# A change to a kernel

A Trainium2 kernel in raw Bass. Each change is traced through the code before it is run; then its result is given, and at the end why.

## The inputs

From the reference program:

~~~python
kernel_name = 'mk_decoder_preln_d2_seqx_r8_6e50c3'
~~~

The reference program's inputs, by name, type and shape:

~~~text
x: float32 [2, 256, 512]
ctx_4096: float32 [2, 512, 512]
L0_attn_wq: float32 [512, 512]
L0_attn_wk: float32 [512, 16]
L0_attn_wv: float32 [512, 16]
L0_attn_wo: float32 [512, 512]
L0_xattn_x1_scale: float32 [1]
L0_xattn_x1_zp: float32 [1]
L0_xattn_x2_scale: float32 [1]
L0_xattn_x2_zp: float32 [1]
L0_ffn_W_base: float32 [512, 512]
L0_ffn_b_base: float32 [512]
L0_ffn_W_router: float32 [8, 512]
L0_ffn_A: float32 [8, 16, 512]
L0_ffn_B: float32 [8, 512, 16]
L1_attn_wq: float32 [512, 512]
L1_attn_bq: float32 [512]
L1_attn_wk: float32 [512, 512]
L1_attn_bk: float32 [512]
L1_attn_wv: float32 [512, 512]
L1_attn_bv: float32 [512]
L1_attn_wl: float32 [512, 512]
L1_attn_bl: float32 [512]
L1_xattn_Wq: float32 [1536, 512]
L1_xattn_Wk: float32 [384, 512]
L1_xattn_Wv: float32 [384, 512]
L1_xattn_Wo: float32 [512, 1536]
L1_ffn_W_org: float32 [512, 512]
L1_ffn_lora_down: float32 [8, 512, 64]
L1_ffn_lora_up: float32 [8, 64, 512]
L1_ffn_lora_keys: float32 [8, 128]
L1_ffn_Wq: float32 [128, 512]
~~~

## The kernel

This version passes the check below. Parts that the changes do not touch are left out, as marked.

~~~python
from contextlib import ExitStack
import math
import concourse.bass as bass
from concourse import mybir
F32 = mybir.dt.float32
F32R = mybir.dt.float32r
BF16 = mybir.dt.bfloat16
ALU = mybir.AluOpType
ACT = mybir.ActivationFunctionType
AX = mybir.AxisListType.X
D = 512
B = 2
T = 256
P = 128
NI = T // P
C = D // P
NH, HD = 32, 16
NG = P // 4
KV, GQ, XD = 4, 4, 96
CTX = 512
SX = CTX + T
E0, R0 = 8, 16
E1, R1 = 8, 64
EPS = 1e-5
BIG = 2.0 ** 100
ROUND = 12582912.0
PAIRS1 = [(0, 0), (0, 1), (0, 2), (1, 0), (1, 1), (2, 0)]
ROWS1 = 4 + 16 * len(PAIRS1)
SX_SCALE = 1.0 / math.sqrt(XD)
ITEMS = [("wq0", 4, 512, 0), ("wkv0", 4, 32, 1), ("ctxn0", 4, 512, None), ("ctxn1", 4, 512, None), ("wo0", 4, 512, 2),
# ... lines 31 to 35 left out
LOW_ON_VECTOR = ("wq0", "wk1")
ITEM = {name: k for k, (name, _, _, _) in enumerate(ITEMS)}
SCHEDULE = [("norm", 0, 0), ("turn", 0, 0), ("w", "wq0"), ("norm", 0, 1), ("w", "wkv0"), ("consts",), ("qkv0", 0), ("turn", 0, 1), ("qkv0", 1),
# ... lines 39 to 47 left out
UNITS4 = [(kv, b) for kv in range(KV) for b in range(B)]
# ... lines 49 to 75 left out
def program(nc, dram, out, counts, schedule):
    found, total, sems = {}, {}, {}
    ctx = ExitStack()
    def semaphore(kind):
        if kind not in sems:
            sems[kind] = ctx.enter_context(nc.semaphore(kind))
        return sems[kind]
    def ev(kind, *key, by=1):
        total[kind] = total.get(kind, 0) + by
        found[(kind, *key)] = total[kind]
        return semaphore(kind), by
    def on(kind, *key):
        return semaphore(kind), counts.get((kind, *key), 1)
    def so_far(kind):
        return semaphore(kind), total[kind]
    place, banks_of = {}, {}
    def bank(pe, ring, key, *drains):
        n = banks_of.get(id(ring), 0)
        banks_of[id(ring)] = n + 1
        tile, readers = ring[n % len(ring)]
        for reader in readers:
            pe.wait_ge(*on(*reader))
        readers[:] = drains
        place[key] = tile
        return tile
    with ctx:
        def sb(name, shape, dt=F32):
            return ctx.enter_context(nc.sbuf_tensor(name, shape, dt))
        X = sb("X", [P, B * NI, D])
        H = sb("H", [P, NI, D])
        HH = sb("HH", [P, B, C, T], F32R)
        HL = sb("HL", [P, B, C, T], F32R)
        STK = sb("STK", [P, 16384], F32R)
        STAGE = [sb(f"stage{n}", [P, 2048]) for n in range(2)]
        WH = [sb(f"WH{n}", [P, 2048], F32R) for n in range(3)]
        WL = [sb(f"WL{n}", [P, 2048], F32R) for n in range(3)]
        PT = [sb(f"PT{n}", [P, 1536]) for n in range(2)]
        VX = sb("VX", [P, 5184])
        SG = sb("SG", [P, 2048], F32R)
        ON = sb("ON", [P, 1024])
# ... lines 116 to 118 left out
        MT = sb("MT", [NH, T], F32R)
        MX = sb("MX", [P, B, NI, NH])
        DIAG = sb("DIAG", [P, 2, 512], BF16)
# ... lines 122 to 143 left out
        ringA = [(ctx.enter_context(nc.psum_tensor(f"psA{n}", [P, 512], F32)), []) for n in range(5)]
        ringB = [(ctx.enter_context(nc.psum_tensor(f"psB{n}", [P, 512], F32)), []) for n in range(3)]
        def q2n(b):
            return VX[:, b * 1024:(b + 1) * 1024].bitcast(BF16).rearrange("p (c n) -> p c n", c=C)
        def corr(b):
            return VX[:, 2048 + b * 512:2560 + b * 512]
        bias0 = VX[:, 3072:3584]
        def q1t(b):
            return VX[:, 3584 + b * 512:4096 + b * 512].bitcast(BF16).rearrange("p (c t) -> p c t", c=C)
        q1n = VX[:, 4608:5120].bitcast(BF16).rearrange("p (i n) -> p i n", i=NI)
        VP = VX[:, 0:NG * 17].rearrange("p (g d) -> p g d", d=17)
        OTS = VX[:, 1088:1088 + 4096].rearrange("p (h t) -> p h t", t=P)
        def vx(b):
            return VX[:, b * 2328:(b + 1) * 2328].rearrange("p (s k d) -> p s k d", s=6, k=KV)
        def qs0(b):
            return STK[:, b * 8192:(b + 1) * 8192].rearrange("p (h t) -> p h t", h=NH)
        def st1(u, what):
            o = (u % 3) * 8192 + what * 4096
            return STK[:, :].bitcast(BF16)[:, o:o + 4096].rearrange("p (h t) -> p h t", h=NH)
        def group(u, what, rows, g):
            o = (u % 3) * 8192 + what * 4096 + g
            return STK[:, :].bitcast(BF16)[rows, o:o + 32 * 127 + 1:32]
        v1 = STK[0:HD, 12288:16384].bitcast(F32)
        def kx(b, half):
            o = b * 6144 + half * 3072
            return STK[:, o:o + 3072].rearrange("p (k s) -> p k s", k=KV)
        def qx(n, half):
            o = 12288 + (n % 2) * 2048 + half * 1024
            return STK[:, o:o + 1024].rearrange("p (h t) -> p h t", h=GQ)
        sg4 = SG[:, :].rearrange("p (s m t) -> p s m t", s=2, m=C)
# ... lines 174 to 176 left out
        def sent0(g):
            return ON[g % 2 * 32:g % 2 * 32 + 2 * HD, :].rearrange("p (h t) -> p h t", h=4)
        def item(name):
            _, r, c, slot = ITEMS[ITEM[name]]
            return tuple(w[slot][:, 0:r * c].rearrange("p (r c) -> p r c", r=r) for w in (WH, WL))
        def plain(ap):
            return ap.bitcast(F32)
        last_use = {"wq0": ("p_v0", 1), "wkv0": ("p_v0", 1), "wo0": ("p_y", "out0", 1, 1), "wbase": ("p_y", "ffn0", 1, 1),
                    "wexp": ("p_g0", 1), "wexpb": ("p_y", "ffn0", 1, 1), "wq1": ("p_q1", 1, 0, 1), "wk1": ("p_q1", 1, 1, 1),
                    "wv1": ("p_q1", 1, 2, 1), "wxk": ("p_kx", "kvlat", 1, 3), "wxv": ("p_vx", "kvlat", 1, 1),
                    "ctxt0": ("p_vx", "kvctx", 0, 3), "ctxt1": ("p_vx", "kvctx", 1, 3)}
        for kv in range(KV):
            last_use[f"wxq{kv}"] = ("p_q4", kv, 1, 1)
            last_use[f"wxo{kv}"] = ("p_y", "out4", kv, 1, 1)
        scratch0 = nc.dram_tensor("scratch0", (B, 2, D, T), F32, kind="Internal").ap()
        scratch1 = nc.dram_tensor("scratch1", (B, 2, 3, NI, HD, NH // C, C * P), BF16, kind="Internal").ap()
        scratch1v = nc.dram_tensor("scratch1v", (B, NI, HD, NH // C, C * P), F32, kind="Internal").ap()
        scratch3 = nc.dram_tensor("scratch3", (B, 2, D, T), F32, kind="Internal").ap()
        scratch2 = nc.dram_tensor("scratch2", (B * NI, D, P), F32, kind="Internal").ap()
# ... lines 196 to 204 left out
        def _(pe):
            def split_mm(o, sh, sl, mh, ml, first, last):
                pe.matmul(o, sh, mh, start=first, stop=False)
                pe.matmul(o, sh, ml, start=False, stop=False)
                return pe.matmul(o, sl, mh, start=False, stop=last)
# ... lines 210 to 224 left out
            def scores1(pe, u, g4):
                if g4 == 0:
                    pe.wait_ge(*on(f"d_l1_{u % 3}", u))
                t = bank(pe, ringA, ("s1", u, g4), ("m1", u, g4))
                for j in range(4):
                    g = 4 * g4 + j
                    last = pe.matmul(t[:, j * P:(j + 1) * P], group(u, 0, slice(0, 4 + HD), g), group(u, 1, slice(0, 4 + HD), g), start=True, stop=True)
                last.then_inc(*ev("p_s1", u, g4))
            def turn1(pe, u):
                pe.wait_ge(*on("d_v1", u))
                t = bank(pe, ringA, ("v1", u), ("vp", u))
                for g in range(NG):
                    last = pe.transpose(t[:, g * HD:(g + 1) * HD], v1[:, g:g + 32 * 127 + 1:32], ident[0:HD, 0:HD])
                last.then_inc(*ev("p_v1", u))
            def scores4(pe, kv, b, n):
                i, h, j = n // 8, n // 2 % 4, n % 2
                if n == 0:
                    pe.wait_ge(*on("q4_low", kv, b, 1))
                    pe.wait_ge(*on("kx_low", "kvlat", b, KV - 1))
                t = bank(pe, ringA, ("s4", kv, b, n), ("m4", kv, b, n))
                pe.matmul(t[:, 0:384], qx(2 * kv + b, 0)[0:XD, h, i * P:(i + 1) * P], kx(b, 0)[0:XD, kv, j * 384:(j + 1) * 384],
                          start=True, stop=True).then_inc(*ev("p_s4", kv, b, n))
            def values0(pe, b, g):
                pt = PT[g % 2]
                pe.wait_ge(*on("e0", b, g, 2))
                for j in range(2):
                    t = bank(pe, ringB, ("o0", b, g, j), ("on0", b, g, j))
                    tv = t[0:2 * HD, :].rearrange("p (h q) -> p h q", h=2)
                    late = pt[:, 1024 + j * T:1024 + (j + 1) * T].rearrange("p (h q) -> p h q", h=2)
                    pe.matmul(t[0:2 * HD, :], V0[:, b, 0, :], pt[:, j * 512:(j + 1) * 512], start=True, stop=False, skip_group_check=True)
                    pe.matmul(tv[:, :, P:T], V0[:, b, 1, :], late, start=False, stop=True, skip_group_check=True).then_inc(*ev("p_o0", b, g, j))
            pe.wait_ge(*on("ident"))
            for step in schedule:
# ... lines 258 to 442 left out
                elif what in ("kvctx", "kvlat"):
# ... lines 444 to 448 left out
                    else:
                        pe.wait_ge(*on("h_low", 4, b, NI - 1))
                        xh, xl = HH[:, b, :, :], HL[:, b, :, :]
                        n, tiles = T, 2
                    pe.wait_ge(*on("split", "wxk"))
                    wh, wl = item("wxk")
                    for kv in range(KV):
                        t = bank(pe, ringA, (what, b, kv), ("kx_low", what, b, kv))
                        for c in range(C):
                            last = split_mm(t[0:XD, 0:n], wh[:, c, kv * XD:(kv + 1) * XD], wl[:, c, kv * XD:(kv + 1) * XD],
                                            xh[:, c, :], xl[:, c, :], c == 0, c == C - 1)
                        last.then_inc(*ev("p_kx", what, b, kv))
                    pe.wait_ge(*on("split", "wxv"))
                    wh, wl = item("wxv")
                    for st in range(tiles):
                        t = bank(pe, ringA, (what, "v", b, st), ("vx", what, b, st))
                        for c in range(C):
                            last = split_mm(t[:, 0:KV * XD], xh[:, c, st * P:(st + 1) * P], xl[:, c, st * P:(st + 1) * P],
                                            wh[:, c, :], wl[:, c, :], c == 0, c == C - 1)
                        last.then_inc(*ev("p_vx", what, b, st))
                elif what == "q4":
                    kv, b, j = k
                    pe.wait_ge(*on("split", f"wxq{kv}"))
                    pe.wait_ge(*on("h_low", 4, b, NI - 1))
                    wh, wl = item(f"wxq{kv}")
                    t = bank(pe, ringA, ("q4", kv, b, j), ("q4_low", kv, b, j))
                    for h in range(2):
                        f = (2 * j + h) * XD
                        for c in range(C):
                            last = split_mm(t[0:XD, h * T:(h + 1) * T], wh[:, c, f:f + XD], wl[:, c, f:f + XD],
                                            HH[:, b, c, :], HL[:, b, c, :], c == 0, c == C - 1)
                    last.then_inc(*ev("p_q4", kv, b, j))
                elif what == "smax4":
# ... lines 482 to 489 left out
                elif what == "att4":
                    kv, b, other, h0, h1 = k
                    n = 2 * kv + b
                    if h0 == 0:
                        pe.wait_ge(*on("d_m4", kv, b))
                        pe.wait_ge(*on("vx", "kvlat", b, 1))
                        pe.wait_ge(*on("kx_ones"))
                        for i in range(NI):
                            bank(pe, ringB, ("o4", kv, b, i), ("on4", kv, b, i))
                    def values4(h):
                        pt = PT[h % 2][:, :].rearrange("p (s q) -> p s q", q=T)
                        pe.wait_ge(*on("e4", kv, b, h, 2))
                        for i in range(NI):
                            for st in range(6):
                                last = pe.matmul(place[("o4", kv, b, i)][:, h * (XD + 1):(h + 1) * (XD + 1)], pt[:, st, i * P:(i + 1) * P], vx(b)[:, st, kv, :],
                                                 start=st == 0, stop=st == 5)
                        last.then_inc(*ev("p_o4", kv, b, h))
                    for h in range(h0, h1):
                        for s2 in range(3):
                            t = bank(pe, ringA, ("t4", kv, b, h, s2), ("e4", kv, b, h, s2))
                            for j in range(2):
                                o = t[:, j * T:(j + 1) * T]
                                ks = slice((2 * s2 + j) * P, (2 * s2 + j + 1) * P)
                                pe.matmul(o, kx(b, 0)[0:XD + 1, kv, ks], qx(n, 0)[0:XD + 1, h, :], start=True, stop=False)
                                pe.matmul(o, kx(b, 0)[0:XD, kv, ks], qx(n, 1)[0:XD, h, :], start=False, stop=False)
                                last = pe.matmul(o, kx(b, 1)[0:XD, kv, ks], qx(n, 0)[0:XD, h, :], start=False, stop=True)
                            last.then_inc(*ev("p_t4", kv, b, h, s2))
                            if other:
                                scores4(pe, *other, 4 * h + s2)
                        if other:
                            scores4(pe, *other, 4 * h + 3)
                        if h >= 1:
                            values4(h - 1)
                    if h1 == GQ:
                        values4(GQ - 1)
                elif what == "turn4":
                    kv, b = k
                    for i in range(NI):
# ... lines 528 to 587 left out
        def _(act):
            def turned1(act, u):
                act.wait_ge(*on("p_v1", u))
                if u:
                    act.wait_ge(*on("p_o1", u - 1, 7))
                act.wait_ge(*on("vp_ones"))
                act.activation(VP[:, :, 0:HD], place[("v1", u)][:, :].rearrange("p (g d) -> p g d", d=HD), ACT.Copy).then_inc(*ev("vp", u))
            def high0(act, b, c):
                act.wait_ge(*on("p_v0", b))
                act.wait_ge(*on("normed0", b, c))
                act.activation(HH[:, b, c, :], on0, ACT.Copy).then_inc(*ev("ot0_high", b, c))
            def outs1(act, u, g4):
                act.wait_ge(*on("p_o1", u, g4))
                if g4 == 0 and u:
                    act.wait_ge(*on("d_o1", u - 1))
                act.activation(OTS[0:17, :, :].rearrange("p h (j g) -> p g h j", j=4)[:, 4 * g4:4 * g4 + 4, :, :],
                               place[("o1", u, g4)][0:17, :].rearrange("p (g h j) -> p g h j", g=4, h=NH), ACT.Copy).then_inc(*ev("ots", u, g4))
            for step in schedule:
# ... lines 606 to 680 left out
                elif what == "att1":
                    u, other = k
                    for g4 in range(NG // 4):
# ... lines 684 to 690 left out
                        act.activation(PT[g4 // 3 % 2][:, g4 % 3 * 512:(g4 % 3 + 1) * 512], place[("t1", u, g4)][:, :], ACT.Exp,
                                       scale=0.25).then_inc(*ev("e1", u, g4))
                        if g4 >= 2:
                            outs1(act, u, g4 - 2)
# ... lines 695 to 698 left out
                elif what in ("kvctx", "kvlat"):
                    b, = k
                    s0, n = (0, CTX) if what == "kvctx" else (CTX, T)
                    for kv in range(KV):
                        act.wait_ge(*on("p_kx", what, b, kv))
                        act.activation(kx(b, 0)[0:XD, kv, s0:s0 + n], place[(what, b, kv)][0:XD, 0:n], ACT.Copy).then_inc(*ev("kx_high", what, b, kv))
                    for st in range(n // P):
                        act.wait_ge(*on("p_vx", what, b, st))
                        act.wait_ge(*on("vx_ones"))
                        act.activation(vx(b)[:, s0 // P + st, :, 0:XD], place[(what, "v", b, st)][:, 0:KV * XD].rearrange("p (k d) -> p k d", k=KV),
                                       ACT.Copy).then_inc(*ev("vx", what, b, st))
                elif what == "q4":
                    kv, b, j = k
                    n = 2 * kv + b
                    act.wait_ge(*on("p_q4", kv, b, j))
                    if n >= 2:
                        act.wait_ge(*on("p_t4", (n - 2) // 2, n % 2, GQ - 1, 2))
                    act.activation(qx(n, 0)[0:XD, 2 * j:2 * j + 2, :], place[("q4", kv, b, j)][0:XD, :].rearrange("p (h t) -> p h t", h=2),
                                   ACT.Copy).then_inc(*ev("q4_high", kv, b, j))
                elif what == "mrow4":
                    kv, b = k
                    act.wait_ge(*on("p_mr4", kv, b))
                    if kv or b:
                        act.wait_ge(*on("d_m4", *UNITS4[2 * kv + b - 1]))
                    act.activation(MT[0:8, 0:P], place[("mr4", kv, b)][0:8, 0:P], ACT.Copy, scale=-1.0).then_inc(*ev("mrow4", kv, b))
                elif what == "att4":
                    kv, b, other, h0, h1 = k
                    for h in range(h0, h1):
                        if h >= 2:
                            act.wait_ge(*on("p_o4", kv, b, h - 2))
                        elif kv or b:
                            act.wait_ge(*on("p_o4", *UNITS4[2 * kv + b - 1], h + 2))
                        for s2 in range(3):
                            act.wait_ge(*on("p_t4", kv, b, h, s2))
                            act.activation(PT[h % 2][:, s2 * 512:(s2 + 1) * 512], place[("t4", kv, b, h, s2)][:, :], ACT.Exp,
                                           scale=SX_SCALE).then_inc(*ev("e4", kv, b, h, s2))
                elif what == "turn4":
                    kv, b = k
                    for i in range(NI):
                        act.wait_ge(*on("p_ot4", kv, b, i))
                        if kv or b:
                            act.wait_ge(*on("p_y", "out4", *UNITS4[2 * kv + b - 1], i))
                        act.activation(sg3[:, 0, :, i * P:(i + 1) * P], place[("ot4", kv, b, i)][:, 0:384].rearrange("p (c t) -> p c t", c=3),
                                       ACT.Copy).then_inc(*ev("ot4_high", kv, b, i))
                elif what == "ffn1a":
                    b, = k
# ... lines 745 to 749 left out
                    for mp in range(2):
                        act.wait_ge(*on("p_dn", b, mp))
                        act.wait_ge(*on("cc", b))
                        for j in range(2):
                            m = 2 * mp + j
                            act.activation(sg4[:, 0, m, :], place[("dn", b, mp)][:, j * T:(j + 1) * T], ACT.Copy,
                                           scale=small[:, 44 + m:45 + m]).then_inc(*ev("dn_high", b, m))
        @block.vector
        def _(dve):
            def link(ins):
                ins.then_inc(*ev("v_step"))
                dve.wait_ge(semaphore("v_step"), total["v_step"])
            def maxima0(dve, b, n):
                i, g = (0, n) if n < 8 else (1, n - 8)
                per = 4 // (i + 1)
                dve.wait_ge(*on("p_s0", b, n))
                dve.tensor_reduce(MX[:, b, i, g * per:(g + 1) * per], place[("s0", b, n)][:, :].rearrange("p (h k) -> p h k", h=per),
                                  AX, ALU.max).then_inc(*ev("m0", b, n))
            def normed0(dve, b, c):
                dve.wait_ge(*on(f"d_ot0_{c}", b))
                if b or c:
                    dve.wait_ge(*so_far("normed0"))
                    dve.wait_ge(*so_far("ot0_low"))
                link(dve.reciprocal(rsum0, sum0[:, c, :]))
                dve.tensor_tensor(out=on0, in0=ot0[:, c, :], in1=rsum0, op=ALU.mult).then_inc(*ev("normed0", b, c))
            def low0(dve, b, c):
                dve.wait_ge(*on("ot0_high", b, c))
                low(HL[:, b, c, :], on0, HH[:, b, c, :], ("ot0_low", b, c))
            def maxima1(dve, u, g4):
                dve.wait_ge(*on("p_s1", u, g4))
                dve.tensor_reduce(mx1[:, (u % 2) * 32 + 4 * g4:(u % 2) * 32 + 4 * g4 + 4], place[("s1", u, g4)][:, :].rearrange("p (g k) -> p g k", g=4),
                                  AX, ALU.max).then_inc(*ev("m1", u, g4))
            def maxima4(dve, kv, b, n0, n1):
                if n0 == 0 and (kv or b):
                    dve.wait_ge(*on("p_mr4", *UNITS4[2 * kv + b - 1]))
                for n in range(n0, n1):
                    dve.wait_ge(*on("p_s4", kv, b, n))
                    dve.tensor_reduce(small[:, n:n + 1], place[("s4", kv, b, n)][:, 0:384], AX, ALU.max).then_inc(*ev("m4", kv, b, n))
                if n1 == 16:
                    dve.wait_ge(*on("m4", kv, b, 15))
                    dve.tensor_reduce(small[:, 16:24], small[:, 0:16].rearrange("p (g j) -> p g j", j=2), AX, ALU.max).then_inc(*ev("m4s", kv, b))
            mx1 = MX[:, :, :, :].rearrange("p b i h -> p (b i h)")
            def low(o, t, high, key):
                dve.tensor_tensor(out=o, in0=t, in1=plain(high), op=ALU.subtract).then_inc(*ev(*key))
# ... lines 794 to 805 left out
            for step in schedule:
# ... lines 807 to 875 left out
                    def copied(g):
                        for j in range(2):
                            dve.wait_ge(*on("p_o0", b, g, j))
                            if b or g >= 2:
                                dve.wait_ge(*on(f"d_on{g % 2}", *((b, g - 2) if g >= 2 else (b - 1, NH // 4 - 2 + g))))
                            dve.tensor_copy(sent0(g)[:, 2 * j:2 * j + 2, :], place[("o0", b, g, j)][0:2 * HD, :].rearrange("p (h t) -> p h t", h=2)
                                            ).then_inc(*ev("on0", b, g, j))
# ... lines 883 to 982 left out
                    def projected(n):
                        for mp in range(2):
                            dve.wait_ge(*on("p_q1", b, n, mp))
                            dve.tensor_tensor(out=proj1[n][:, 2 * mp:2 * mp + 2, :, :], in0=place[("q1", b, n, mp)][:, :].rearrange("p (m i t) -> p m i t", m=2, i=NI),
                                              in1=biases[:, n, 2 * mp:2 * mp + 2].unsqueeze(2).unsqueeze(3).broadcast_to([P, 2, NI, P]), op=ALU.add
                                              ).then_inc(*ev("qkv1", b, n, mp))
                    def split3(n):
                        dve.wait_ge(*on("part_high", b, n))
                        dve.tensor_tensor(out=flat1[n], in0=flat1[n], in1=parts1[:, n, 0, :], op=ALU.subtract).then_inc(*ev("rest", b, n))
                        dve.wait_ge(*on("part_mid", b, n))
                        dve.tensor_tensor(out=parts1[:, n, 2, :], in0=flat1[n], in1=parts1[:, n, 1, :], op=ALU.subtract).then_inc(*ev("part_low", b, n))
# ... lines 994 to 1003 left out
                    def diag(u, g4):
                        if g4 >= 2:
                            dve.wait_ge(*on("p_t1", u, g4 - 2))
                        elif u:
                            dve.wait_ge(*on("p_t1", u - 1, 6 + g4))
                        m = mx1[:, (u % 2) * 32 + 4 * g4:(u % 2) * 32 + 4 * g4 + 4]
                        dve.tensor_tensor(out=DIAG[:, g4 % 2, :].rearrange("p (g k) -> p g k", g=4), in0=negid[:, :].unsqueeze(1).broadcast_to([P, 4, P]),
                                          in1=m.unsqueeze(2).broadcast_to([P, 4, P]), op=ALU.mult).then_inc(*ev("diag", u, g4))
# ... lines 1012 to 1037 left out
                elif what in ("kvctx", "kvlat"):
                    b, = k
                    s0, n = (0, CTX) if what == "kvctx" else (CTX, T)
                    for kv in range(KV):
                        dve.wait_ge(*on("kx_high", what, b, kv))
                        low(kx(b, 1)[0:XD, kv, s0:s0 + n], place[(what, b, kv)][0:XD, 0:n], kx(b, 0)[0:XD, kv, s0:s0 + n], ("kx_low", what, b, kv))
                    if what == "kvctx" and b == 0:
                        dve.wait_ge(*on("d_w2", 3))
                        dve.wait_ge(*on("d_o1", 3))
                        dve.memset(vx(0)[:, :, :, XD:XD + 1], 1.0)
                        dve.memset(vx(1)[:, :, :, XD:XD + 1], 1.0).then_inc(*ev("vx_ones"))
                elif what == "q4":
                    kv, b, j = k
                    n = 2 * kv + b
                    dve.wait_ge(*on("q4_high", kv, b, j))
                    low(qx(n, 1)[0:XD, 2 * j:2 * j + 2, :], place[("q4", kv, b, j)][0:XD, :].rearrange("p (h t) -> p h t", h=2),
                        qx(n, 0)[0:XD, 2 * j:2 * j + 2, :], ("q4_low", kv, b, j))
                elif what == "smax4":
                    maxima4(dve, *k, 0, 16)
                elif what == "att4":
                    kv, b, other, h0, h1 = k
                    if other:
                        maxima4(dve, *other, 4 * h0, 4 * h1)
                    for i in range(NI if h1 == GQ else 0):
                        dve.wait_ge(*on("p_o4", kv, b, GQ - 1))
                        tv = place[("o4", kv, b, i)][:, 0:GQ * (XD + 1)].rearrange("p (h d) -> p h d", h=GQ)
                        if kv or b or i:
                            dve.wait_ge(*so_far("on4"))
                        link(dve.reciprocal(rden[:, 4 * i:4 * i + 4], tv[:, :, XD]))
                        if kv or b:
                            dve.wait_ge(*on("p_ot4", *UNITS4[2 * kv + b - 1], i))
                        dve.tensor_tensor(out=ON[:, i * 384:(i + 1) * 384].rearrange("p (h d) -> p h d", h=GQ), in0=tv[:, :, 0:XD],
                                          in1=rden[:, 4 * i:4 * i + 4].unsqueeze(2).broadcast_to([P, GQ, XD]), op=ALU.mult).then_inc(*ev("on4", kv, b, i))
                elif what == "turn4":
                    kv, b = k
# ... lines 1073 to 1112 left out
        def _(pool):
            def load(n):
                if n >= len(ITEMS):
                    return
                name, r, c, _ = ITEMS[n]
                if n >= 2:
                    before, _, _, slot = ITEMS[n - 2]
                    pool.wait_ge(*(on("q2", int(before[-1])) if slot is None else on("split_v" if before in LOW_ON_VECTOR else "split", before)))
                pool.dma_start(STAGE[n % 2][:, 0:r * c].rearrange("p (r c) -> p r c", r=r),
                               dram[name].rearrange("(r p) c -> p r c", p=P)).then_inc(*ev(f"d_stage{n % 2}", name, by=16))
# ... lines 1123 to 1131 left out
            for step in schedule:
# ... lines 1133 to 1168 left out
                elif what == "kvlat" and k[0] == 1:
                    pool.wait_ge(*on("p_t1", 3, NG // 4 - 1))
                    pool.wait_ge(*so_far("rstd"))
                    pool.wait_ge(*on("consts"))
                    for b in range(B):
                        pool.memset(plain(kx(b, 0)[XD:XD + 1, :, :]), 1.0).then_inc(*ev("kx_ones"))
                        pool.wait_ge(*so_far("kx_ones"))
                elif what == "norm":
# ... lines 1177 to 1180 left out
        def _(sp):
            sp.dma_start(X[:, 0:2, :], dram["x"][0:T, :].rearrange("(i p) d -> p i d", p=P)).then_inc(*ev("d_x0", by=16))
            sp.dma_start(sc[:, 0:4], dram["scales"].partition_broadcast(P)).then_inc(*ev("d_sc", by=16))
            sp.dma_start(X[:, 2:4, :], dram["x"][T:2 * T, :].rearrange("(i p) d -> p i d", p=P)).then_inc(*ev("d_x1", by=16))
            sp.dma_start(biases[:, :, :], dram["biases1"]).then_inc(*ev("d_biases", by=16))
            sp.dma_start(bias0, dram["bias0"].partition_broadcast(P)).then_inc(*ev("d_bias0", by=16))
            sp.dma_start(keys_t[:, :], dram["keys"]).then_inc(*ev("d_mix", by=16))
            sp.dma_start(wqx[:, :, :], dram["wqx"].rearrange("(c p) k -> p c k", p=P)).then_inc(*ev("d_mix", by=16))
            for step in schedule:
                what, *k = step
# ... lines 1191 to 1261 left out
                elif what == "loadv":
# ... lines 1263 to 1265 left out
                    if u:
                        sp.wait_ge(*on("p_v1", u - 1))
                    sp.dma_start(v1, scratch1v[b, i, :, :, :].rearrange("d h f -> d (h f)")).then_inc(*ev("d_v1", u, by=16))
                elif what == "att1":
                    u, other = k
# ... lines 1271 to 1275 left out
                    for m in range(C):
                        sp.dma_start(scratch2[u, m * P:(m + 1) * P, :].rearrange("(h d) t -> d h t", d=HD),
                                     OTS[0:HD, :, :].rearrange("p (h m) t -> p m h t", m=C)[:, m, :, :]).then_inc(*ev("d_w2", u, by=16))
                    sp.dma_start(ON[0:NH, 512:512 + P], OTS[HD:HD + 1, :, :]).then_inc(*ev("d_o1", u, by=16))
                    sp.wait_ge(*on("d_w2", u))
                    sp.dma_start(ON[:, 0:512].rearrange("p (m t) -> p m t", m=C), scratch2[u, 0:D, :].rearrange("(m p) t -> p m t", p=P)
                                 ).then_inc(*ev("d_o1", u, by=16))
                    sp.wait_ge(*on("d_o1", u))
                elif what == "mrow4":
                    kv, b = k
                    sp.wait_ge(*on("mrow4", kv, b))
                    for i in range(NI):
                        sp.dma_start(plain(qx(2 * kv + b, 0)[XD:XD + 1, :, i * P:(i + 1) * P]), plain(MT[i * 4:(i + 1) * 4, 0:P])
                                     ).then_inc(*ev("d_m4", kv, b, by=16))
                    sp.wait_ge(*on("d_m4", kv, b))
                elif what == "ffn1b":
                    b, = k
                    for i in range(NI):
                        sp.wait_ge(*on("x", "ffn1", b, i))
                        sp.dma_start(out[b * T + i * P:b * T + (i + 1) * P, :], X[:, 2 * b + i, :]).then_inc(*ev("d_out", by=16))
            if schedule[-1][0] != "ffn1b":
                sp.wait_ge(*on("finished"))
                sp.dma_start(out.rearrange("(i p) d -> p i d", p=P), X[:, :, :]).then_inc(*ev("d_out", by=16))
            sp.wait_ge(*on("d_out"))
    return found
def kernel(**inputs):
    import numpy as np
    import concourse.bacc as bacc
    from concourse.bass_utils import run_bass_kernel_spmd as run
    a = {k: np.asarray(v) for k, v in inputs.items()}
    t = {
        "x": a["x"].reshape(B * T, D), "wq0": a["L0_attn_wq"], "wo0": a["L0_attn_wo"],
        "wkv0": np.concatenate([a["L0_attn_wk"], a["L0_attn_wv"]], axis=1),
        "ctxn0": a["ctx_4096"][0], "ctxn1": a["ctx_4096"][1], "ctxt0": a["ctx_4096"][0].T, "ctxt1": a["ctx_4096"][1].T,
        "scales": np.concatenate([a[f"L0_xattn_{n}"] for n in ("x1_scale", "x1_zp", "x2_scale", "x2_zp")]),
        "wbase": a["L0_ffn_W_base"].T, "bias0": a["L0_ffn_b_base"],
        "wexp": np.concatenate([a["L0_ffn_A"].reshape(E0 * R0, D).T, a["L0_ffn_W_router"].T], axis=1),
        "wexpb": a["L0_ffn_B"].transpose(0, 2, 1).reshape(E0 * R0, D),
        "wq1": a["L1_attn_wq"].T, "wk1": a["L1_attn_wk"].T, "wv1": a["L1_attn_wv"].T,
        "biases1": np.stack([a[f"L1_attn_b{n}"].reshape(C, P).T for n in "qkv"], axis=1),
        "wxk": a["L1_xattn_Wk"].T, "wxv": a["L1_xattn_Wv"].T,
        "worg": a["L1_ffn_W_org"].T, "wdown": a["L1_ffn_lora_down"].transpose(1, 0, 2).reshape(D, E1 * R1),
        "wup": a["L1_ffn_lora_up"].reshape(E1 * R1, D), "keys": a["L1_ffn_lora_keys"].T, "wqx": a["L1_ffn_Wq"].T,
    }
    for kv in range(KV):
        t[f"wxq{kv}"] = a["L1_xattn_Wq"].T[:, kv * GQ * XD:(kv + 1) * GQ * XD]
        t[f"wxo{kv}"] = a["L1_xattn_Wo"].T[kv * GQ * XD:(kv + 1) * GQ * XD, :]
    arrays = {f"in_{k}": np.ascontiguousarray(v) for k, v in t.items()}
    def build(counts):
        nc = bacc.Bacc("TRN2", target_bir_lowering=False, num_devices=1, dynamic_dma_scratch_size=8192)
        dram = {k: nc.dram_tensor(f"in_{k}", arrays[f"in_{k}"].shape, mybir.dt.from_np(arrays[f"in_{k}"].dtype), kind="ExternalInput").ap() for k in t}
        out = nc.dram_tensor("out_0", (B * T, D), F32, kind="ExternalOutput").ap()
        return nc, program(nc, dram, out, counts, SCHEDULE)
    _, counts = build({})
    nc, _ = build(counts)
    got = run(nc, [arrays], core_ids=[0]).results[0]["out_0"]
    return got.reshape(B, T, D)
~~~

## The check

Each version is built for the chip and then run in the instruction-level simulator with its race detector on. The run must end, and the outputs must be finite and agree with the reference within bounds. A version can fail by a data race, a semaphore race, a deadlock, NaN or inf, wrong values, a read of memory that it has not written, or a refusal by the build. The simulator fills memory that was never written with NaN and refuses most reads of bytes that still belong to an earlier tile.

## Change 1, to the kernel above

~~~diff
--- before.py
+++ after.py
@@ -167,6 +167,9 @@
         def kx(b, half):
             o = b * 6144 + half * 3072
             return STK[:, o:o + 3072].rearrange("p (k s) -> p k s", k=KV)
+        LAG4 = 2
+        def slot4(st):
+            return PT[st // 3][:, st % 3 * 512:(st % 3 + 1) * 512].rearrange("p (h q) -> p h q", h=2)
         def qx(n, half):
             o = 12288 + (n % 2) * 2048 + half * 1024
             return STK[:, o:o + 1024].rearrange("p (h t) -> p h t", h=GQ)
@@ -183,7 +186,7 @@
             return ap.bitcast(F32)
         last_use = {"wq0": ("p_v0", 1), "wkv0": ("p_v0", 1), "wo0": ("p_y", "out0", 1, 1), "wbase": ("p_y", "ffn0", 1, 1),
                     "wexp": ("p_g0", 1), "wexpb": ("p_y", "ffn0", 1, 1), "wq1": ("p_q1", 1, 0, 1), "wk1": ("p_q1", 1, 1, 1),
-                    "wv1": ("p_q1", 1, 2, 1), "wxk": ("p_kx", "kvlat", 1, 3), "wxv": ("p_vx", "kvlat", 1, 1),
+                    "wv1": ("p_q1", 1, 2, 1), "wxk": ("p_kx", "kvlat", 1, 2), "wxv": ("p_vx", "kvlat", 1, 1),
                     "ctxt0": ("p_vx", "kvctx", 0, 3), "ctxt1": ("p_vx", "kvctx", 1, 3)}
         for kv in range(KV):
             last_use[f"wxq{kv}"] = ("p_q4", kv, 1, 1)
@@ -240,7 +243,11 @@
                 i, h, j = n // 8, n // 2 % 4, n % 2
                 if n == 0:
                     pe.wait_ge(*on("q4_low", kv, b, 1))
-                    pe.wait_ge(*on("kx_low", "kvlat", b, KV - 1))
+                    pe.wait_ge(*on("kx_low", "kvlat", b, 2))
+                    if kv == KV - 1:
+                        pe.wait_ge(*on("d_kxp"))
+                if n == 6:
+                    pe.wait_ge(*on("d_q4p", kv, b))
                 t = bank(pe, ringA, ("s4", kv, b, n), ("m4", kv, b, n))
                 pe.matmul(t[:, 0:384], qx(2 * kv + b, 0)[0:XD, h, i * P:(i + 1) * P], kx(b, 0)[0:XD, kv, j * 384:(j + 1) * 384],
                           start=True, stop=True).then_inc(*ev("p_s4", kv, b, n))
@@ -452,12 +459,12 @@
                         n, tiles = T, 2
                     pe.wait_ge(*on("split", "wxk"))
                     wh, wl = item("wxk")
-                    for kv in range(KV):
-                        t = bank(pe, ringA, (what, b, kv), ("kx_low", what, b, kv))
+                    for m in range(3):
+                        t = bank(pe, ringA, (what, b, m), ("kx_low", what, b, m))
                         for c in range(C):
-                            last = split_mm(t[0:XD, 0:n], wh[:, c, kv * XD:(kv + 1) * XD], wl[:, c, kv * XD:(kv + 1) * XD],
+                            last = split_mm(t[:, 0:n], wh[:, c, m * P:(m + 1) * P], wl[:, c, m * P:(m + 1) * P],
                                             xh[:, c, :], xl[:, c, :], c == 0, c == C - 1)
-                        last.then_inc(*ev("p_kx", what, b, kv))
+                        last.then_inc(*ev("p_kx", what, b, m))
                     pe.wait_ge(*on("split", "wxv"))
                     wh, wl = item("wxv")
                     for st in range(tiles):
@@ -472,10 +479,9 @@
                     pe.wait_ge(*on("h_low", 4, b, NI - 1))
                     wh, wl = item(f"wxq{kv}")
                     t = bank(pe, ringA, ("q4", kv, b, j), ("q4_low", kv, b, j))
-                    for h in range(2):
-                        f = (2 * j + h) * XD
+                    for m in ((0, 1), (2,))[j]:
                         for c in range(C):
-                            last = split_mm(t[0:XD, h * T:(h + 1) * T], wh[:, c, f:f + XD], wl[:, c, f:f + XD],
+                            last = split_mm(t[:, m % 2 * T:(m % 2 + 1) * T], wh[:, c, m * P:(m + 1) * P], wl[:, c, m * P:(m + 1) * P],
                                             HH[:, b, c, :], HL[:, b, c, :], c == 0, c == C - 1)
                     last.then_inc(*ev("p_q4", kv, b, j))
                 elif what == "smax4":
@@ -496,32 +502,32 @@
                         pe.wait_ge(*on("kx_ones"))
                         for i in range(NI):
                             bank(pe, ringB, ("o4", kv, b, i), ("on4", kv, b, i))
-                    def values4(h):
-                        pt = PT[h % 2][:, :].rearrange("p (s q) -> p s q", q=T)
-                        pe.wait_ge(*on("e4", kv, b, h, 2))
+                    def values4(s):
+                        hp, st = divmod(s, 6)
+                        pt = slot4(st)
+                        pe.wait_ge(*on("e4", kv, b, s))
                         for i in range(NI):
-                            for st in range(6):
-                                last = pe.matmul(place[("o4", kv, b, i)][:, h * (XD + 1):(h + 1) * (XD + 1)], pt[:, st, i * P:(i + 1) * P], vx(b)[:, st, kv, :],
-                                                 start=st == 0, stop=st == 5)
-                        last.then_inc(*ev("p_o4", kv, b, h))
-                    for h in range(h0, h1):
-                        for s2 in range(3):
-                            t = bank(pe, ringA, ("t4", kv, b, h, s2), ("e4", kv, b, h, s2))
                             for j in range(2):
-                                o = t[:, j * T:(j + 1) * T]
-                                ks = slice((2 * s2 + j) * P, (2 * s2 + j + 1) * P)
-                                pe.matmul(o, kx(b, 0)[0:XD + 1, kv, ks], qx(n, 0)[0:XD + 1, h, :], start=True, stop=False)
-                                pe.matmul(o, kx(b, 0)[0:XD, kv, ks], qx(n, 1)[0:XD, h, :], start=False, stop=False)
-                                last = pe.matmul(o, kx(b, 1)[0:XD, kv, ks], qx(n, 0)[0:XD, h, :], start=False, stop=True)
-                            last.then_inc(*ev("p_t4", kv, b, h, s2))
-                            if other:
-                                scores4(pe, *other, 4 * h + s2)
+                                h = 2 * hp + j
+                                last = pe.matmul(place[("o4", kv, b, i)][:, h * (XD + 1):(h + 1) * (XD + 1)], pt[:, j, i * P:(i + 1) * P], vx(b)[:, st, kv, :],
+                                                 start=s == 0 and j == 0, stop=st == 5, skip_group_check=True)
+                        last.then_inc(*ev("p_o4", kv, b, s))
+                    for s in range(3 * h0, 3 * h1):
+                        hp, st = divmod(s, 6)
+                        ks = slice(st * P, (st + 1) * P)
+                        t = bank(pe, ringA, ("t4", kv, b, s), ("e4", kv, b, s))
+                        o = t[:, :].rearrange("p (h q) -> p h q", h=2)
+                        pe.matmul(o, kx(b, 0)[0:XD + 1, kv, ks], qx(n, 0)[0:XD + 1, 2 * hp:2 * hp + 2, :], start=True, stop=False)
+                        pe.matmul(o, kx(b, 0)[0:XD, kv, ks], qx(n, 1)[0:XD, 2 * hp:2 * hp + 2, :], start=False, stop=False)
+                        pe.matmul(o, kx(b, 1)[0:XD, kv, ks], qx(n, 0)[0:XD, 2 * hp:2 * hp + 2, :], start=False, stop=True).then_inc(*ev("p_t4", kv, b, s))
                         if other:
-                            scores4(pe, *other, 4 * h + 3)
-                        if h >= 1:
-                            values4(h - 1)
+                            for m in range((4 * s + 2) // 3, (4 * s + 6) // 3):
+                                scores4(pe, *other, m)
+                        if s >= LAG4:
+                            values4(s - LAG4)
                     if h1 == GQ:
-                        values4(GQ - 1)
+                        for s in range(12 - LAG4, 12):
+                            values4(s)
                 elif what == "turn4":
                     kv, b = k
                     for i in range(NI):
@@ -699,9 +705,9 @@
                 elif what in ("kvctx", "kvlat"):
                     b, = k
                     s0, n = (0, CTX) if what == "kvctx" else (CTX, T)
-                    for kv in range(KV):
-                        act.wait_ge(*on("p_kx", what, b, kv))
-                        act.activation(kx(b, 0)[0:XD, kv, s0:s0 + n], place[(what, b, kv)][0:XD, 0:n], ACT.Copy).then_inc(*ev("kx_high", what, b, kv))
+                    for m in range(3):
+                        act.wait_ge(*on("p_kx", what, b, m))
+                        act.activation(kx(b, 0)[:, m, s0:s0 + n], place[(what, b, m)][:, 0:n], ACT.Copy).then_inc(*ev("kx_high", what, b, m))
                     for st in range(n // P):
                         act.wait_ge(*on("p_vx", what, b, st))
                         act.wait_ge(*on("vx_ones"))
@@ -712,8 +718,9 @@
                     n = 2 * kv + b
                     act.wait_ge(*on("p_q4", kv, b, j))
                     if n >= 2:
-                        act.wait_ge(*on("p_t4", (n - 2) // 2, n % 2, GQ - 1, 2))
-                    act.activation(qx(n, 0)[0:XD, 2 * j:2 * j + 2, :], place[("q4", kv, b, j)][0:XD, :].rearrange("p (h t) -> p h t", h=2),
+                        act.wait_ge(*on("p_t4", (n - 2) // 2, n % 2, 11))
+                    w = 2 - j
+                    act.activation(qx(n, 0)[:, 2 * j:2 * j + w, :], place[("q4", kv, b, j)][:, 0:w * T].rearrange("p (h t) -> p h t", h=w),
                                    ACT.Copy).then_inc(*ev("q4_high", kv, b, j))
                 elif what == "mrow4":
                     kv, b = k
@@ -723,15 +730,14 @@
                     act.activation(MT[0:8, 0:P], place[("mr4", kv, b)][0:8, 0:P], ACT.Copy, scale=-1.0).then_inc(*ev("mrow4", kv, b))
                 elif what == "att4":
                     kv, b, other, h0, h1 = k
-                    for h in range(h0, h1):
-                        if h >= 2:
-                            act.wait_ge(*on("p_o4", kv, b, h - 2))
+                    for s in range(3 * h0, 3 * h1):
+                        if s >= 6:
+                            act.wait_ge(*on("p_o4", kv, b, s - 6))
                         elif kv or b:
-                            act.wait_ge(*on("p_o4", *UNITS4[2 * kv + b - 1], h + 2))
-                        for s2 in range(3):
-                            act.wait_ge(*on("p_t4", kv, b, h, s2))
-                            act.activation(PT[h % 2][:, s2 * 512:(s2 + 1) * 512], place[("t4", kv, b, h, s2)][:, :], ACT.Exp,
-                                           scale=SX_SCALE).then_inc(*ev("e4", kv, b, h, s2))
+                            act.wait_ge(*on("p_o4", *UNITS4[2 * kv + b - 1], s + 6))
+                        act.wait_ge(*on("p_t4", kv, b, s))
+                        act.activation(slot4(s % 6), place[("t4", kv, b, s)][:, :].rearrange("p (h q) -> p h q", h=2), ACT.Exp,
+                                       scale=SX_SCALE).then_inc(*ev("e4", kv, b, s))
                 elif what == "turn4":
                     kv, b = k
                     for i in range(NI):
@@ -1038,9 +1044,9 @@
                 elif what in ("kvctx", "kvlat"):
                     b, = k
                     s0, n = (0, CTX) if what == "kvctx" else (CTX, T)
-                    for kv in range(KV):
-                        dve.wait_ge(*on("kx_high", what, b, kv))
-                        low(kx(b, 1)[0:XD, kv, s0:s0 + n], place[(what, b, kv)][0:XD, 0:n], kx(b, 0)[0:XD, kv, s0:s0 + n], ("kx_low", what, b, kv))
+                    for m in range(3):
+                        dve.wait_ge(*on("kx_high", what, b, m))
+                        low(kx(b, 1)[:, m, s0:s0 + n], place[(what, b, m)][:, 0:n], kx(b, 0)[:, m, s0:s0 + n], ("kx_low", what, b, m))
                     if what == "kvctx" and b == 0:
                         dve.wait_ge(*on("d_w2", 3))
                         dve.wait_ge(*on("d_o1", 3))
@@ -1050,8 +1056,9 @@
                     kv, b, j = k
                     n = 2 * kv + b
                     dve.wait_ge(*on("q4_high", kv, b, j))
-                    low(qx(n, 1)[0:XD, 2 * j:2 * j + 2, :], place[("q4", kv, b, j)][0:XD, :].rearrange("p (h t) -> p h t", h=2),
-                        qx(n, 0)[0:XD, 2 * j:2 * j + 2, :], ("q4_low", kv, b, j))
+                    w = 2 - j
+                    low(qx(n, 1)[:, 2 * j:2 * j + w, :], place[("q4", kv, b, j)][:, 0:w * T].rearrange("p (h t) -> p h t", h=w),
+                        qx(n, 0)[:, 2 * j:2 * j + w, :], ("q4_low", kv, b, j))
                 elif what == "smax4":
                     maxima4(dve, *k, 0, 16)
                 elif what == "att4":
@@ -1059,7 +1066,7 @@
                     if other:
                         maxima4(dve, *other, 4 * h0, 4 * h1)
                     for i in range(NI if h1 == GQ else 0):
-                        dve.wait_ge(*on("p_o4", kv, b, GQ - 1))
+                        dve.wait_ge(*on("p_o4", kv, b, 11))
                         tv = place[("o4", kv, b, i)][:, 0:GQ * (XD + 1)].rearrange("p (h d) -> p h d", h=GQ)
                         if kv or b or i:
                             dve.wait_ge(*so_far("on4"))
@@ -1170,6 +1177,7 @@
                     pool.wait_ge(*on("p_t1", 3, NG // 4 - 1))
                     pool.wait_ge(*so_far("rstd"))
                     pool.wait_ge(*on("consts"))
+                    pool.wait_ge(*on("d_kxp"))
                     for b in range(B):
                         pool.memset(plain(kx(b, 0)[XD:XD + 1, :, :]), 1.0).then_inc(*ev("kx_ones"))
                         pool.wait_ge(*so_far("kx_ones"))
@@ -1281,6 +1289,20 @@
                     sp.dma_start(ON[:, 0:512].rearrange("p (m t) -> p m t", m=C), scratch2[u, 0:D, :].rearrange("(m p) t -> p m t", p=P)
                                  ).then_inc(*ev("d_o1", u, by=16))
                     sp.wait_ge(*on("d_o1", u))
+                elif what in ("kvctx", "kvlat"):
+                    b, = k
+                    s0, n = (0, CTX) if what == "kvctx" else (CTX, T)
+                    both = STK[:, b * 6144:(b + 1) * 6144].rearrange("p (s k t) -> p s k t", s=2, k=KV)
+                    for m in range(3):
+                        sp.wait_ge(*on("kx_low", what, b, m))
+                        sp.dma_start(plain(both[32 * m:32 * m + 32, :, KV - 1, s0:s0 + n]), plain(both[XD:P, :, m, s0:s0 + n])).then_inc(*ev("d_kxp", what, b, by=16))
+                elif what == "q4" and k[2] == 1:
+                    kv, b, _ = k
+                    o = 12288 + b * 2048
+                    both = STK[:, o:o + 2048].rearrange("p (s h t) -> p s h t", s=2, h=GQ)
+                    for m in range(3):
+                        sp.wait_ge(*on("q4_low", kv, b, m // 2))
+                        sp.dma_start(plain(both[32 * m:32 * m + 32, :, GQ - 1, :]), plain(both[XD:P, :, m, :])).then_inc(*ev("d_q4p", kv, b, by=16))
                 elif what == "mrow4":
                     kv, b = k
                     sp.wait_ge(*on("mrow4", kv, b))
@@ -1300,6 +1322,9 @@
     return found
 def kernel(**inputs):
     import numpy as np
+    def packed(w):
+        heads = w.reshape(D, 4, XD)
+        return np.concatenate([np.concatenate([heads[:, m], heads[:, 3, 32 * m:32 * m + 32]], axis=1) for m in range(3)], axis=1)
     import concourse.bacc as bacc
     from concourse.bass_utils import run_bass_kernel_spmd as run
     a = {k: np.asarray(v) for k, v in inputs.items()}
@@ -1313,12 +1338,12 @@
         "wexpb": a["L0_ffn_B"].transpose(0, 2, 1).reshape(E0 * R0, D),
         "wq1": a["L1_attn_wq"].T, "wk1": a["L1_attn_wk"].T, "wv1": a["L1_attn_wv"].T,
         "biases1": np.stack([a[f"L1_attn_b{n}"].reshape(C, P).T for n in "qkv"], axis=1),
-        "wxk": a["L1_xattn_Wk"].T, "wxv": a["L1_xattn_Wv"].T,
+        "wxk": packed(a["L1_xattn_Wk"].T), "wxv": a["L1_xattn_Wv"].T,
         "worg": a["L1_ffn_W_org"].T, "wdown": a["L1_ffn_lora_down"].transpose(1, 0, 2).reshape(D, E1 * R1),
         "wup": a["L1_ffn_lora_up"].reshape(E1 * R1, D), "keys": a["L1_ffn_lora_keys"].T, "wqx": a["L1_ffn_Wq"].T,
     }
     for kv in range(KV):
-        t[f"wxq{kv}"] = a["L1_xattn_Wq"].T[:, kv * GQ * XD:(kv + 1) * GQ * XD]
+        t[f"wxq{kv}"] = packed(a["L1_xattn_Wq"].T[:, kv * GQ * XD:(kv + 1) * GQ * XD])
         t[f"wxo{kv}"] = a["L1_xattn_Wo"].T[kv * GQ * XD:(kv + 1) * GQ * XD, :]
     arrays = {f"in_{k}": np.ascontiguousarray(v) for k, v in t.items()}
     def build(counts):
~~~

### Trace

1. Hunks in order.
 - `slot4`, `LAG4`: six slots of 512 columns over `PT[0]`, `PT[1]`.
 - `last_use["wxk"]`: now index 2.
 - `scores4`: waits `kx_low` 2, `d_kxp` for kv 3, `d_q4p` at n 6.
 - PE `kvctx`/`kvlat`: three 128-row products, ringA.
 - PE `q4`: two products for j 0, one for j 1.
 - PE `att4`: 12 steps s, two heads per ringA bank; `o4` groups share a ringB bank.
 - ACT `kx_high`, `q4_high`: full 128 partitions. ACT `att4`: per s.
 - DVE `kx_low`, `q4_low`: full 128 partitions; `p_o4` index 11.
 - Pool: one wait on `d_kxp` before the memset of row 96.
 - SP: copies of partitions 96:128 of slots 0..2 into slot 3, semaphores `d_kxp`, `d_q4p`.
 - Host: `packed` for `wxk` and `wxq`.

2. Packing. `heads = w.reshape(D, 4, XD)`, block m = head m (96 columns) plus columns 32m..32m+31 of head 3, so 3 × 128 = 384 columns, the old width. After the product, block m has head m on partitions 0..95 and a third of head 3 on 96..127. SP copies 96:128 of slot m to `32 * m:32 * m + 32` of slot 3. For m = 0, 1, 2 this fills partitions 0..95 of slot 3. `both` for b has s stride 3072 and k stride 768, matching `kx(b, half)`. The `q4` view has s stride 1024 and h stride 256, matching `qx`. Each DMA's partition dimension comes first, so it is a legal SBUF pattern, and head 3 is correctly assembled.

3. PE `q4`. j 0 gives m 0, 1 into columns 0..255 and 256..511; j 1 gives m 2, `m % 2` = 0, columns 0..255. ACT and DVE use w = 2, then 1: slots 0, 1, then 2. Every PSUM column read was written. The outputs are 128 partitions, and both operands have equal shapes [128, w, 256].

4. Scores interleave. m runs from (4s+2)//3 to (4s+6)//3: s 0 gives 0, 1; s 1 gives 2; s 2 gives 3; s 3 gives 4, 5; s 5 gives 7; s 11 gives 15. All 16 appear once. At s = 3·h1 − 1 the end is 4·h1, matching `maxima4(dve, *other, 4 * h0, 4 * h1)`. DVE therefore waits for nothing PE has not issued in the step.

5. `values4` accumulation. Four heads of 97 columns, 388 in all, share one bank per i. `start=s == 0 and j == 0` clears the written-bits of that bank once. Is head 1's first product then right? Its bits are clear, so it overwrites; heads 2 and 3 at s 6 do the same. The Trainium skill's PSUM page describes this idiom: `first_mm` only on the first matmul in that bank and quadrants, with groups on disjoint columns. All 128 partitions are written, so the quadrants agree. It closes.

6. PT slots. e4(s) writes slot s % 6. For s >= 6 ACT waits `p_o4` s − 6; for s < 6 in later units it waits the previous unit's s + 6. PE issues values4(s − 6) at step s − 4, before t4(s). There is no cycle: e4(6) needs o4(0), issued at s 2. The t4 moving operand is 2 × 256 = 512 columns and the output is one full bank, which is legal.

7. Row 96 of `qx`. q4_high now writes it, the SP copy reads it, and the `mrow4` DMA overwrites it with the negated maximum. Can mrow4 overtake the copy? mrow4 follows the maxima, which include n 6; PE waits `on("d_q4p", kv, b)` there. The keys match `ev("d_q4p", kv, b, by=16)`, so the value is 48·(number of units so far). For the first unit that is 48. This orders the copies before the DMA, provided a later unit's copies are not in flight first. The schedule that decides that is left out. ACT's overwrite waits `p_t4` 11 of unit n − 2, the last reader.

8. Row 96 of `kx`. The new writers are kx_high (ACT) for rows 0..127 and kx_low for half 1; the new readers are kx_low, which reads half 0, and the SP copy of rows 96..127. Pool's `memset(plain(kx(b, 0)[XD:XD + 1, :, :]), 1.0)` must follow all of these. The only added guard is `pool.wait_ge(*on("d_kxp"))`.
 What value does that give? `on` returns `counts.get((kind, *key), 1)`, here key `("d_kxp",)`. `ev("d_kxp", what, b, by=16)` stores `found[("d_kxp", what, b)]`. The stored keys are `("d_kxp", "kvctx", 0)` and so on, never `("d_kxp",)`. No other printed line increments `d_kxp`. The lookup falls to the default, and the wait is for 1. The intended total is 4 steps × 3 DMAs × 16 = 192.

9. Contrast with other bare waits. `on("kx_ones")` has `ev("kx_ones")`, stored as `("kx_ones",)`; `on("d_out")` has `ev("d_out", by=16)`. Those resolve to full counts. `d_kxp` does not, and the `scores4` wait for kv 3 has the same value of 1.

10. Which increments can meet a wait for 1? In the first SP step reached for `d_kxp`, SP issues m 0 after kx_low 0, m 1 after kx_low 1 and m 2 after kx_low 2, with no wait on `d_kxp` between them. The three are in flight together. The Trainium skill's DMA page says that DMAs are not ordered by issuing engine or queue, that an intermediate count does not tell what landed, and warns of two DMAs in flight sharing a semaphore. So the increment of any of the three can be the one that meets it. The wait orders Pool behind none of them in particular: a semaphore race.

11. The data consequence. At the Pool step `kvlat` 1, the other waits are `p_t1`, `so_far("rstd")`, `consts` and `so_far("kx_ones")`; none names kx_high, kx_low or the copies of `kvlat`. ACT's `kx(b, 0)[:, m, s0:s0 + n]` for b 1 writes row 96, columns 512..767, unordered with the memset. The SP copy reads row 96 of slots 0..2, unordered too. In the old kernel ACT wrote only `[0:XD]`, so row 96 was Pool's alone. This is a data race, and ones may be overwritten by head 3's values, or head 3 may receive ones. It lies behind Pool's wait in time.

12. Remaining places. `last_use["wxk"]` at `p_kx` 2 names the last product, and PE increments it. The `kx_low` 2 wait covers slots 0..2 for kv 0..2. `p_t4` and `p_o4` index 11 exist in every unit. SP's kvctx step blocks on kx_low, which needs PE, ACT, DVE and Pool's `split` in schedule order; the printed lines show no cycle. Parts of the schedule are left out.

13. Weighing. The packing, accumulation and slot reuse hold. The fault is the `d_kxp` wait resolving to 1. It has two faces: the wait can be met by different unordered DMA increments, and the memset races with ACT's writes and SP's reads. The ambiguous wait comes before the memset in Pool's order, so a semaphore race is forecast first, with the data race a close second.

Verdict before the run: it fails with a semaphore race (chance of passing: 4 in 100).

### Result

The version failed with a semaphore race.

~~~text
SemaphoreRace: Pool (I-7097) waits for semaphore $178 d_kxp >= 1, which can be met by SP (I-7403) (incremented it to 16) and also by SP (I-7419) (incremented it to 144): on hardware the wait may pass after either.
~~~

## Trying a fix

Steps 8 to 10 found this: the key-less lookup of `d_kxp` defaults to Pool's printed 1, which SP's increments to 16 and 144 can both meet. Storing the count key-less yields 192. `d_q4p` also lets units share a count, so SP should wait after each unit's copies.

~~~diff
--- before.py
+++ after.py
@@ -1296,5 +1296,5 @@
                     for m in range(3):
                         sp.wait_ge(*on("kx_low", what, b, m))
-                        sp.dma_start(plain(both[32 * m:32 * m + 32, :, KV - 1, s0:s0 + n]), plain(both[XD:P, :, m, s0:s0 + n])).then_inc(*ev("d_kxp", what, b, by=16))
+                        sp.dma_start(plain(both[32 * m:32 * m + 32, :, KV - 1, s0:s0 + n]), plain(both[XD:P, :, m, s0:s0 + n])).then_inc(*ev("d_kxp", by=16))
                 elif what == "q4" and k[2] == 1:
                     kv, b, _ = k
@@ -1304,4 +1304,5 @@
                         sp.wait_ge(*on("q4_low", kv, b, m // 2))
                         sp.dma_start(plain(both[32 * m:32 * m + 32, :, GQ - 1, :]), plain(both[XD:P, :, m, :])).then_inc(*ev("d_q4p", kv, b, by=16))
+                    sp.wait_ge(*on("d_q4p", kv, b))
                 elif what == "mrow4":
                     kv, b = k
~~~

Both bare waits now resolve to 192, the whole sum of `d_kxp`, so no subset of copies meets them, and Pool's memset follows the copies and, through `kx_low`, the writes of row 96. The wait on `d_q4p` keeps the next unit's increments behind the counted ones. Neither wait needs a later step on its own engine. The main risk is a left-out line that uses an old index, or a further race hidden behind the first; passing remains more likely. Chance of passing: 82 in 100.

The patched version passed the check.

The pass bears out the wait for the full `d_kxp` count, which is 192 if the left-out schedule has the four steps once each; the patched version was not run on a chip. That hunk cures the fault, and the packing stays. The units do share the running total of `d_q4p`, but no message names it, and whether one unit's copies can meet another unit's wait rests on the left-out schedule: from the third unit, `q4_high` waits for `p_t4` 11 of two units before. SP's added wait was not tested alone, so it may order more than is needed.

## Why change 1 failed

The deciding rule comes from the check's message: a wait must not be one that different unordered increments can each meet. The Trainium skill's DMA page adds that only the full count means the data has landed. Before the change ACT wrote only `[0:XD]`, and no copy read row 96. A chip would likely be harmed (not run): the memset can overlap the new copies or come before ACT's write of row 96, which then replaces the ones. The wait in `scores4` for kv 3, also for 1, does not show that head 3 has arrived in slot 3.

The trace in hindsight. The forecast was right, and by the true cause. Step 8 decided it, by comparing the looked-up key with the stored ones; its intended total recounts as 4 × 3 × 16 = 192.

Step 10 is too narrow with "the increment of any of the three can be the one that meets it". The message names the DMA that brings the count to 144, the ninth, so the candidates span at least three steps.

Step 11's data race is likely but was not shown by a run; whether `so_far("rstd")` orders some of it rests on left-out lines. The patched version removes it through the full count, since each copy follows its `kx_low`. Step 7 left the order of the units' copies to the schedule; the patched version adds a wait there, so its pass does not settle whether the change alone was safe. Step 12's view that there is no cycle is supported in the simulator only.

To carry over. When a change adds a wait looked up by key with a default, match the full key against the one stored at the increment; a missing key here becomes a wait for 1, which any of several in-flight DMAs can meet.
